# A change to a kernel

A Trainium2 kernel in raw Bass. Each change is traced through the code before it is run; then its result is given, and at the end why.

## The inputs

From the reference program:

~~~python
kernel_name = 'mk_xattn_ffn_d4_seqx_r8_612d60'
~~~

The reference program's inputs, by name, type and shape:

~~~text
x: float32 [8, 128, 128]
ctx_1024: float32 [8, 128, 128]
L0_xattn_wq_w: float32 [128, 128]
L0_xattn_wq_b: float32 [128]
L0_xattn_wk_w: float32 [128, 128]
L0_xattn_wk_b: float32 [128]
L0_xattn_wv_w: float32 [128, 128]
L0_xattn_wv_b: float32 [128]
L0_xattn_wo_w: float32 [128, 128]
L0_xattn_wo_b: float32 [128]
L0_ffn_Wg: float32 [128, 8]
L0_ffn_gamma: float32 [8, 128]
L0_ffn_beta: float32 [8, 128]
L0_ffn_W1: float32 [8, 128, 512]
L0_ffn_b1: float32 [8, 512]
L0_ffn_W2: float32 [8, 512, 128]
L0_ffn_b2: float32 [8, 128]
L1_xattn_Wk: float32 [128, 128]
L1_xattn_bk: float32 [128]
L1_xattn_Wv: float32 [128, 128]
L1_xattn_bv: float32 [128]
L1_xattn_Wq: float32 [16, 128, 128]
L1_xattn_bq: float32 [16, 128]
L1_xattn_Wo: float32 [2048, 128]
L1_xattn_bo: float32 [128]
L1_xattn_Wg: float32 [128, 512]
L1_xattn_bg: float32 [512]
L1_xattn_Wl: float32 [128, 512]
L1_xattn_bl: float32 [512]
L1_xattn_Wm: float32 [512, 128]
L1_xattn_bm: float32 [128]
L1_xattn_g1: float32 [128]
L1_xattn_b1: float32 [128]
L1_xattn_g2: float32 [128]
L1_xattn_b2: float32 [128]
L1_ffn_Wg: float32 [128, 16]
L1_ffn_bg: float32 [16]
L1_ffn_bias: float32 [16]
L1_ffn_W1: float32 [16, 128, 256]
L1_ffn_b1: float32 [16, 256]
L1_ffn_W2: float32 [16, 256, 128]
L1_ffn_b2: float32 [16, 128]
L2_xattn_Wq: float32 [128, 128]
L2_xattn_bq: float32 [128]
L2_xattn_Wk: float32 [128, 128]
L2_xattn_bk: float32 [128]
L2_xattn_Wv: float32 [128, 128]
L2_xattn_bv: float32 [128]
L2_xattn_Wo: float32 [128, 128]
L2_xattn_bo: float32 [128]
L2_ffn_router_w: float32 [8, 128]
L2_ffn_w_gate: float32 [8, 128, 512]
L2_ffn_w_up: float32 [8, 128, 512]
L2_ffn_w_down: float32 [8, 512, 128]
L3_xattn_w_sim: float32 [384]
L3_xattn_b_sim: float32 [1]
L3_xattn_W_qv: float32 [512, 128]
L3_xattn_b_qv: float32 [128]
L3_ffn_router_w: float32 [8, 128]
L3_ffn_router_b: float32 [8]
L3_ffn_w1: float32 [8, 128, 512]
L3_ffn_b1: float32 [8, 512]
L3_ffn_w2: float32 [8, 512, 128]
L3_ffn_b2: float32 [8, 128]
L3_ffn_gamma: float32 [128]
L3_ffn_beta: float32 [128]
~~~

## The kernel

This version passes the check below. Parts that the changes do not touch are left out, as marked.

~~~python
import concourse.bass as bass
from concourse import mybir
from contextlib import ExitStack
NB, P, D = 8, 128, 128
T = NB * P
H = 16
DH = D // H
E0, F0 = 8, 512
E1, F1 = 16, 256
E2, F2 = 8, 512
F3 = 512
FM = 512
# ... lines 13 to 17 left out
    at = 0
# ... lines 19 to 22 left out
_place(COLS, [("bq0", 1), ("bk0", 1), ("gamma0", E0), ("beta0", E0 + 1), ("b1_0", E0 * F0 // P),
              ("bk1", 1), ("bq1", H), ("bg1", FM // P), ("bl1", FM // P), ("b1_1", E1 * F1 // P),
              ("bq2", 1), ("bk2", 1), ("w1s", 1), ("w2s", 1), ("w3s", 1), ("b1_3", F3 // P)])
_place(ROWS, [("bv0", D), ("bo0", D), ("bv1", D), ("bo1", D), ("bm1", D), ("g1", D), ("be1", D),
# ... lines 27 to 37 left out
def pipelined(eng, order, groups, iterations, close):
    for stage, n, back in stages(order, groups, True, False):
        stage(0, n)
    close()
    if iterations > 1:
        with eng.Fori(1, iterations) as it:
            for stage, n, back in stages(order, groups, True, True):
                stage(it - back, n)
            close()
    for stage, n, back in stages(order, groups, False, True):
        stage(iterations - 1, n)
    close()
class Steps:
    def __init__(self, eng, sem):
        self.eng, self.sem, self.n = eng, sem, 0
# ... lines 53 to 55 left out
    def close(self):
# ... lines 57 to 60 left out
def build(nc, x_in, ctx_in, ctxT_in, cols_in, rows_in, sq_in, w0_in, w1q_in, w1o_in, w1m_in, w1_in,
# ... lines 62 to 69 left out
    with ctx:
        def sb(name, shape, dt=F32):
            return ctx.enter_context(nc.sbuf_tensor(name, shape, dt))
        def sem(name):
            return ctx.enter_context(nc.semaphore(name))
# ... lines 75 to 80 left out
        iv = sb("values_ctx", [P, NB, D])
        mv = sb("values_state", [P, NB, D])
        xm = iv
# ... lines 84 to 91 left out
        scratch = sb("scratch", [P, 10, 512])
        hT_all = sb("hidden", [P, 2, 4, 512])
        def part(at, **sizes):
            return scratch[:, at:at + 2, :].rearrange("p a (h t) -> p a h t", **sizes)
# ... lines 96 to 105 left out
        qmk = part(2, t=P)
        mva = part(4, t=D)
        heads = part(6, t=D)
        y_wide = scratch[:, 8, :]
        hT = hT_all
        normed = scratch[:, 4:8, :].rearrange("p (s a) t -> p s (a t)", s=2)
# ... lines 112 to 117 left out
        cw_wide = scratch[:, 0:4, :].rearrange("p (s a) t -> p s (a t)", s=2)
# ... lines 119 to 133 left out
        def head_part(pair, h):
            return pair[h // 8][:, h % 8 * D:(h % 8 + 1) * D]
        def head_group(raw, k):
            return raw[:, 8 * k:8 * k + 8, :].rearrange("p h d -> p (h d)")
# ... lines 138 to 144 stand in the diff
        mean_var = sb("mean_var", [P, NB, 2])
        var_eps = sb("var_eps", [P, NB])
        rstd = sb("rstd", [P, NB])
        neg_max = sb("neg_max", [P, 8, 4])
        neg_max8 = neg_max[:, :, :].rearrange("p (n a) i -> p n (a i)", a=2)
        UNITS = 2 * NB
# ... lines 151 to 156 stand in the diff
        self_arg = sb("self_arg", [P, 2, 4])
        self_exp = sb("self_exp", [P, 2, 4])
        self_w = sb("self_weight", [P, 2, 4])
        ranked = sb("ranked", [P, P + 8])
# ... lines 161 to 180 left out
        def col(name, i=0, n=1):
            at = COLS[name][0] + i
            return cols[:, bass.ds(at, n)] if not isinstance(at, int) else cols[:, at:at + n]
# ... lines 184 to 198 left out
        bank = [banks[i // 2][:, i % 2, :] for i in range(8)]
# ... lines 200 to 217 left out
        dve_steps = sem("dve_steps")
# ... lines 219 to 248 left out
        keptT_done = sem("keptT_done")
        v_kept_ready = sem("v_kept_ready")
        y_attn_done = sem("y_attn_done")
# ... lines 252 to 257 stand in the diff
        wide_probsT_ready = sem("wide_probsT_ready")
        qmk_ready = sem("qmk_ready")
        self_w_ready = sem("self_w_ready")
        mva_ready = sem("mva_ready")
# ... lines 262 to 264 left out
        headsT_ready = sem("headsT_ready")
# ... lines 266 to 342 left out
        class FFN:
            def __init__(self, experts, width, gated, first, bias, up_bias):
                self.E, self.FC, self.gated = experts, width // P, gated
                self.first, self.bias, self.up_bias = first, bias, up_bias
# ... lines 347 to 367 left out
        class Experts(FFN):
            def __init__(self, experts, width, gated, first, bias, before, cw_rows):
                super().__init__(experts, width, gated, first, bias, None)
# ... lines 371 to 429 left out
        def halves(eng, order, f, close, between={}, before_last=None, after_first=None):
# ... lines 431 to 535 left out
        def _(pool):
            st = Steps(pool, pool_steps)
            pool.memset(ident[:, :], 0.0).then_inc(st.sem, st.one())
            pool.memset(head_mask[:, :], 1.0).then_inc(st.sem, st.one())
            pool.memset(neg_half[:, :], -0.5).then_inc(st.sem, st.one())
            pool.memset(ones[:, :], 1.0).then_inc(st.sem, st.one())
# ... lines 542 to 689 left out
            def mlp_rows():
                pool.wait_ge(rows_wanted, 1)
                pool.sem_inc(rows_wanted, -1)
                pool.tensor_tensor(mv[:, :, :], xm[:, :, :], row_b("bm1"), ALU.add).then_inc(rows_added, 1)
                pool.tensor_tensor(x[:, :, :], x[:, :, :], row_b("be2"), ALU.add).then_inc(rows_added, 1)
# ... lines 695 to 703 left out
            def wide_attention():
                def self_products(it, n):
                    if n % 16 == 0:
                        pool.wait_ge(keys_ready, 3 + n // 16)
                    pool.wait_ge(qh_ready, n + 1)
                    tok = slice(n // 16 * 512, n // 16 * 512 + 512)
                    pool.tensor_tensor(scratch[:, 2 + n % 2, :], scratch[:, n % 2, :], qT[:, tok], ALU.mult)\
# ... lines 711 to 719 left out
                def add_row(it, n):
                    four = slice(0, 4) if n == 9 else slice(4, 8)
                    pool.tensor_tensor(xn[:, four, :], xn[:, four, :],
                                       row("bo1")[:, None, :].broadcast_to([P, 4, D]), ALU.add)\
# ... lines 724 to 742 left out
                pipelined(pool, [(lambda it, n: inverse_roots((0,)), (15,), 12), (self_values, range(32), 4),
# ... lines 744 to 748 left out
                          32, 1, st.close)
# ... lines 750 to 761 left out
            pool.memset(scratch[:, 8:10, :], 0.0).then_inc(st.sem, st.one())
# ... lines 763 to 777 left out
        def _(act):
            st = Steps(act, act_steps)
            def evacuate_transposed(dst, also=(), split=False, at=0):
                for half in range(2):
# ... lines 782 to 784 left out
                    act.activation(dst[:, tokens], bank[at + half][:, :], ACT.Copy).then_inc(st.sem, st.one())
                    if split:
                        act.activation(in_hi[:, 0, tokens], bank[at + half][:, :], ACT.Copy)\
# ... lines 788 to 794 left out
                st.close()
            def enter_halves(f, begun=False):
                def take(half):
# ... lines 798 to 801 left out
                    act.activation(in_hi[:, 0, tokens], source, ACT.Copy).then_inc(st.sem, st.one())
                    act.activation(xnT[:, tokens], source, ACT.Copy).then_inc(st.sem, st.one())
# ... lines 804 to 809 left out
            def enter_narrow(prune):
                for half in range(2):
                    tokens = slice(half * 512, (half + 1) * 512)
                    act.wait_ge(keys_projected, 2 * prune + half + 1)
                    act.activation(in_hi[:, 0, tokens], bank[2 + half][:, :], ACT.Identity,
                                   bias=col("bk2" if prune else "bk0")).then_inc(keys_rounded, 1)
                for half in range(2):
# ... lines 817 to 819 left out
                    act.activation(xnT[:, tokens], bank[half][:, :], ACT.Copy).then_inc(feat_ready, 1)
            def narrow_attention(prune):
                def exps(it, n):
                    act.wait_ge(neg_max_ready[prune], n + 1)
                    for i in range(8):
                        h = 8 * (n % 2) + i
                        act.activation(prob[:, n // 2 % 2, h, :], b8(n % (2 if prune else 3))[:, i, :], ACT.Exp,
                                       bias=neg_max8[:, n % 4, i:i + 1],
                                       accum_out=z[:, n // 2 % 2, h:h + 1]).then_inc(exps_done[prune], 1)
                def copy_first(it, n):
                    act.wait_ge(first_turned[prune], n + 1)
                    h = 8 * (n % 2)
                    act.activation(probT_all[n // 4 % 2][:, n // 2 % 2, h:h + 4, :], b4(6), ACT.Copy)\
                        .then_inc(first_copied[prune], 1)
                if prune:
                    pipelined(act, [(exps, range(UNITS), 1), (copy_first, range(UNITS), 2)], UNITS, 1, st.close)
                else:
                    pipelined(act, [(exps, range(UNITS), 1)], UNITS, 1, st.close)
            def round_heads():
                act.wait_ge(w1_attn_loaded, 32)
                for raw, hi in ((wq1, wq_hi), (wo1, wo_hi)):
                    for k in range(2):
                        act.activation(hi[k], head_group(raw, k), ACT.Copy).then_inc(attn_rounded, 1)
            def evacuate_context_keys():
                for half in range(2):
                    act.wait_ge(projected_act, half + 1)
                    act.activation(kT[:, half * 512:(half + 1) * 512], bank[2 + half][:, :], ACT.Identity,
                                   bias=col("bk1")).then_inc(keys_ready, 1)
            def evacuate_state_keys(it, half):
                act.wait_ge(projected_act, half + 3)
                act.activation(qT[:, half * 512:(half + 1) * 512], bank[2 + half][:, :], ACT.Identity,
                               bias=col("bk1")).then_inc(keys_ready, 1)
            def take_tokens(it, half):
# ... lines 853 to 855 left out
                act.activation(xnT[:, tokens], bank[4 + half][:, :], ACT.Copy).then_inc(feat_ready, 1)
                act.activation(in_hi[:, 0, tokens], bank[4 + half][:, :], ACT.Copy)\
                    .then_inc(input_hi_ready, 1)
            def wide_attention():
                def copy_probsT(it, n):
                    act.wait_ge(wide_probsT_done, n + 1)
                    act.activation(probT[:, 0, 4 * (n % 2):4 * (n % 2) + 4, :], b4(3), ACT.Copy)\
                        .then_inc(wide_probsT_ready, 1)
# ... lines 864 to 869 stand in the diff
                def exps(it, n):
                    act.wait_ge(wide_max_ready, n + 1)
                    for i in range(4):
                        act.activation(prob[:, 0, 4 * (n % 2) + i, :], b4(1 + n % 2)[:, i, :],
                                       ACT.Exp, bias=neg_max[:, n % 8, i:i + 1], scale=SC1,
                                       accum_out=z[:, 0, 4 * (n % 2) + i:4 * (n % 2) + i + 1])\
                            .then_inc(wide_probs_ready, 1)
                    act.activation(self_exp[:, n % 2, :], self_arg[:, n % 2, :], ACT.Exp)\
                        .then_inc(wide_probs_ready, 1)
# ... lines 879 to 886 stand in the diff
                act.activation(gap_exp[:, :], gap[:, :], ACT.Exp).then_inc(gap_exp_ready, 1)
            def ffn(f, enter=True, begun=False):
                tokens_in = enter_halves(f, begun) if enter else None
                def hidden(i, n):
                    half, e = n % 2, 2 * i + n // 2
                    for fc in range(f.FC):
# ... lines 893 to 896 left out
                        kw = {"bias": col(f.bias, e * f.FC + fc)} if f.bias else {}
# ... lines 898 to 902 left out
                halves(act, order, f, st.close, {2: router_exp} if f.E > 1 else {})
            def mixed(f):
                tokens_in = enter_halves(f)
                def first_layer(s, fc):
# ... lines 907 to 910 left out
                    kw = {"bias": col(f.bias, e * f.FC + fc)} if f.bias else {}
                    act.activation(h_full[:, j, :], bank[f.hidden_bank(s, fc)][:, :], f.first, **kw)\
                        .then_inc(first_ready, 1)
                def high_part(s, fc):
                    j = f.slot(s, fc)
                    act.wait_ge(weighted_ready, f.weighted_count(s, fc))
                    if f.gated:
                        act.activation(h_hi[:, j, :], bank[f.up_bank(s, fc)][:, :], ACT.Copy).then_inc(hi_ready, 1)
# ... lines 919 to 925 left out
                def round_first(e):
# ... lines 927 to 930 left out
                    act.activation(w_hi[:, e % 2, n], w_in[:, n], ACT.Copy).then_inc(w1_rounded, 1)
                def round_second(e):
# ... lines 933 to 937 left out
                    act.activation(w2_hi[:, e % 2, n], w_out[:, e % 2, n], ACT.Copy).then_inc(w2_rounded, 1)
                def copy_weights():
                    for half in range(2):
                        act.wait_ge(cw_turned, f.at["turned"] + half + 1)
                        act.activation(cwT[0:f.E, half * 512:(half + 1) * 512],
                                       bank[f.turned[half]][0:f.E, :], ACT.Copy).then_inc(cw_rows_ready, 1)
# ... lines 944 to 976 left out
                for half in range(2):
                    act.wait_ge(outputs_done, f.outputs_count(f.steps - 2 + half))
                    act.activation(y_feat[:, 4 * half:4 * half + 4, :], b4(f.sums[half]), ACT.Copy)\
# ... lines 980 to 983 left out
            for dst, half, at, done in ((xnT, 0, 4, feat_ready), (kT, 0, 6, feat_ready_dve),
# ... lines 985 to 987 left out
                act.activation(dst[:, half * 512:(half + 1) * 512], bank[at][:, :], ACT.Copy).then_inc(done, 1)
# ... lines 989 to 991 left out
            take_tokens(0, 0)
            evacuate_state_keys(0, 0)
# ... lines 994 to 1001 left out
            for g in range(2):
                act.wait_ge(x3_neg, 1)
                act.sem_inc(x3_neg, -1)
                for i in range(4):
                    b = 4 * g + i
                    act.activation(prob[:, 0, b, :], b4(g)[:, i, :], ACT.Exp,
                                   bias=neg_max[:, g, i:i + 1], accum_out=z[:, 0, b:b + 1])\
# ... lines 1009 to 1013 left out
            act.activation(batt2[:, :], batt[:, :], ACT.Exp, bias=bstat[:, 0:1],
# ... lines 1015 to 1019 left out
        def _(pe):
            def mm(o, l, rh, start=True, stop=True, **kw):
                return pe.matmul(o, l, rh, start=start, stop=stop, **kw)
            def transpose_half(half, src, at):
                pe.wait_ge(norm_tok_ready, 1)
                pe.sem_inc(norm_tok_ready, -1)
                for i in range(4):
                    t = pe.transpose(b4(at)[:, i, :], src[:, 4 * half + i, :], ident[:, :])
# ... lines 1028 to 1031 left out
            def project(weight, src, at, halves=(0, 1), done=projected):
                for half in halves:
                    mm(bank[at + half][:, :], weight, src[:, half * 512:(half + 1) * 512])\
                        .then_inc(done, 1)
            def project_tok(weight, src, at, halves=(0, 1)):
                for b in range(4 * halves[0], 4 * halves[-1] + 4):
                    m = mm(b4(at + b // 4)[:, b % 4, :], src[:, b * P:(b + 1) * P], weight)
                    if b % 4 == 3:
                        m.then_inc(projected, 1)
            def split_products(o, left, right, start, stop):
                mm(o, left(LOW), right(HIGH), start=start, stop=False)
                mm(o, left(HIGH), right(LOW), start=False, stop=False)
                return mm(o, left(HIGH), right(HIGH), start=False, stop=stop)
            def attention_output(prune, weight, half, at):
                pe.wait_ge(out_copied[prune], (2 if prune else 4) * (half + 1))
                for i in range(4):
                    b = 4 * half + i
                    m = mm(b4(at)[:, i, :], attT[:, b * P:(b + 1) * P], weight)
                m.then_inc(y_attn_done, 1)
            def narrow_attention(prune):
# ... lines 1052 to 1054 left out
                def scores(it, n):
# ... lines 1056 to 1065 left out
                    for left, right in ((q_b_lo, k_mask_hi), (q_b_hi, k_mask_lo), (q_b_hi, k_mask_hi)):
                        for g in range(2):
                            p = slice(32 * (2 * (n % 2) + g), 32 * (2 * (n % 2) + g) + 32)
                            m = mm(banks[n % slots][:, g, :], left[p, at, :],
# ... lines 1070 to 1072 left out
                def turn(it, n):
# ... lines 1074 to 1078 left out
                    for part, done in ((0, first_turned), (1, second_turned)):
# ... lines 1080 to 1083 left out
                        for i in range(4):
                            t = pe.transpose(b4(6 + part)[:, i, :],
                                             prob[:, n // 2 % 2, 8 * (n % 2) + 4 * part + i, :], ident[:, :])
                        t.then_inc(done[prune], 1)
                def head_outputs(o, source, turned, at):
                    for i in range(4):
                        for j in range(4):
                            h = 4 * j + i
                            m = mm(o[32 * j:32 * j + 32, :], source[:, at, h, :], turned[:, at, h, :],
                                   start=(i == 0), stop=(i == 3))
                    return m
                def values(it, n):
# ... lines 1096 to 1099 left out
                    pe.transpose(bank[7][:, 256:256 + P],
                                 r_wide[:, n // 2 % 4, :, :].rearrange("p h d -> p (h d)"), ident[:, :])
                    head_outputs(bank[7][:, 0:P], v_wide, probT_all[0], at).then_inc(out_done[prune], 1)
                def column_sums(it, n):
# ... lines 1104 to 1108 left out
                    for i in range(8):
                        own = slice(32 * (i % 4), 32 * (i % 4) + 32)
                        m = mm(bank[4 + n // 4 % 2][own, 0:P], inverse_column(n, i),
# ... lines 1112 to 1114 left out
                def turn_kept(it, n):
                    pe.wait_ge(kept_ready, n // 4 + 1)
                    pe.transpose(bank[4 + n // 4 % 2][:, P:2 * P], kept[:, :], ident[:, :])\
                        .then_inc(keptT_done, 1)
                def values_kept(it, n):
# ... lines 1120 to 1124 left out
                    for at in range(2):
                        pe.transpose(out_bank[:, at * P:at * P + P],
                                     r_wide[:, n // 4 % 2 * 2 + at, :, :].rearrange("p h d -> p (h d)"), ident[:, :])
# ... lines 1128 to 1139 left out
                if prune:
                    pipelined(pe, [(scores, range(UNITS), 0), (rest_queries, (0,), 0),
                                   (turn_kept, last, 4), (turn, range(UNITS), 2),
# ... lines 1143 to 1145 left out
                else:
                    pipelined(pe, [(scores, range(UNITS), 0), (rest_queries, (0,), 0),
                                   (values, range(1, UNITS, 2), 3), (turn, range(UNITS), 2),
                                   (first_output, (0,), 17)], UNITS, 1, lambda: None)
            def wide_attention():
                def queries(it, n):
                    h, tokens = n % 16, slice(n // 16 * 512, n // 16 * 512 + 512)
                    if n % 16 == 0:
                        pe.wait_ge(input_ready, 1)
                        pe.sem_inc(input_ready, -1)
                    if n == 0:
                        pe.wait_ge(attn_split, 1)
                    elif n == 8:
                        pe.wait_ge(attn_split, 3)
                    split_products(bank[0][:, :], lambda part: head_part((wq_lo, wq_hi)[part], h),
                                   lambda part: (in_lo, in_hi)[part][:, 0, tokens], True, True)\
                        .then_inc(heads_q_done, 1)
                def turn_state(it, n):
                    transpose_half(1, xn, 5)
                def state_rest(it, n):
                    pe.wait_ge(feat_ready, 1)
                    pe.sem_inc(feat_ready, -1)
                    project(w("wk1"), xnT, 2, (1,), projected_act)
# ... lines 1169 to 1182 stand in the diff
                        b = n // 16 * 4 + i
                        mm(b4(1 + n % 2)[:, i, :], qh[:, n % 2, i, :], kT[:, b * P:(b + 1) * P])
                def turn(it, n):
                    pe.wait_ge(wide_probs_ready, 5 * (n + 1))
                    if n == 20:
                        pe.wait_ge(y_read, 1)
                    for i in range(4):
                        t = pe.transpose(b4(3)[:, i, :], prob[:, 0, 4 * (n % 2) + i, :], ident[:, :])
                    t.then_inc(wide_probsT_done, 1)
                def values(it, n):
                    if n == 0:
                        pe.wait_ge(state_values_ready, 2)
                    pe.wait_ge(wide_probsT_ready, n + 1)
                    for i in range(4):
                        m = mm(b4(4)[:, i, :], probT[:, 0, 4 * (n % 2) + i, :], iv[:, n // 16 * 4 + i, :])
# ... lines 1198 to 1203 stand in the diff
                def output(it, n):
                    h = n % 16
                    if n == 0:
                        pe.wait_ge(attn_split, 2)
# ... lines 1208 to 1211 left out
                    pe.wait_ge(headsT_ready, n + 1)
# ... lines 1213 to 1217 left out
                def turn_sums(it, n):
                    pe.wait_ge(y_copied, 1 + n // 16)
                    for i in range(4):
                        t = pe.transpose(b4(3)[:, i, :], y_wide[:, i * P:(i + 1) * P], ident[:, :])
                    t.then_inc(y_turned, 1)
# ... lines 1223 to 1232 stand in the diff
                m.then_inc(router_done, 1)
            def turn_weights(experts):
                pe.wait_ge(cw_ready, 1)
# ... lines 1236 to 1240 left out
                for b in range(NB):
                    t = pe.transpose(b4(4 + b // 4)[0:experts, b % 4, :], cw[:, b, 0:experts], ident[:, :])
                t.then_inc(cwT_done, 1)
            def bias_products(b2, experts):
# ... lines 1245 to 1249 left out
                for b in range(NB):
                    m = mm(b4(4 + b // 4)[:, b % 4, :], cwT[0:experts, b * P:(b + 1) * P], b2[0:experts, :])
                m.then_inc(bias_done, 1)
            def ffn(f, b2=None, source=None, router=None):
# ... lines 1254 to 1284 left out
                def output(i, n):
# ... lines 1286 to 1293 left out
                    for t in range(4):
                        tokens = slice(t * P, (t + 1) * P)
                        for fc in range(f.FC):
                            m = mm(b4(f.output_bank(n))[:, t, :], hT[:, half, fc, tokens], f.w2(sub, fc),
# ... lines 1298 to 1308 left out
                if f.gated:
                    hidden(0, 0)
                    transpose_half(1, source, f.entry_bank(1))
                    output(0, 0)
                    hidden(0, 1)
                    routing()
                    output(0, 1)
                    return
                if f.E == 1:
# ... lines 1318 to 1320 left out
                    output(0, 0)
                    hidden(0, 1)
                    routing()
                    output(0, 1)
                    return
                halves(pe, [(hidden, range(4), 0), (output, range(4), 1)], f, lambda: None, {0: routing},
# ... lines 1327 to 1331 left out
            def mixed(f, b2, source, router):
# ... lines 1333 to 1373 left out
                def turn_weights():
# ... lines 1375 to 1378 left out
                    for half in range(2):
                        if f.gated and half == 1:
                            pe.wait_ge(outputs_read, f.read_count(0))
                        for i in range(4):
                            t = pe.transpose(b4(f.turned[half])[0:f.E, i, :], cw[:, 4 * half + i, 0:f.E],
                                             ident[:, :])
                        t.then_inc(cw_turned, 1)
                def plain_output(s):
# ... lines 1387 to 1400 left out
                    for t in range(4):
                        for fc in range(f.FC):
                            m = mm(b4(f.plain_banks[s])[:, t, :], h_full[:, f.slot(s, fc), t * P:(t + 1) * P],
                                   f.w2(sub, fc), start=(fc == 0), stop=(fc == f.FC - 1))
                    m.then_inc(outputs_done, 1)
                def output(s):
# ... lines 1407 to 1513 left out
            pe.transpose(bank[3][0:NB, 0:P], m_sim[:, :], ident[:, :]).then_inc(x3_mT, 1)
# ... lines 1515 to 1532 left out
            pe.transpose(bank[3][:, 256:256 + NB], batt[:, :], ident[0:NB, 0:NB]).then_inc(x3_bT, 1)
# ... lines 1534 to 1545 left out
        def _(dve):
            st = Steps(dve, dve_steps)
            def norm_stats(half, src, eps):
# ... lines 1549 to 1557 left out
                dve.tensor_scalar(var_eps[:, four], mean_var[:, four, 1], eps, None, ALU.add)\
# ... lines 1559 to 1561 left out
            def norm_apply(half, src, dst, give=None, gamma=None, shift=None, meanwhile=None):
# ... lines 1563 to 1573 left out
                for b in batches:
                    if gamma:
                        dve.scalar_tensor_tensor(dst[:, b, :], src[:, b, :], rstd[:, b:b + 1], shift(b),
                                                 ALU.mult, ALU.add).then_inc(st.sem, st.one())
# ... lines 1578 to 1591 left out
            def add_row_to_x(name):
                dve.tensor_tensor(x[:, :, :], x[:, :, :], row_b(name), ALU.add).then_inc(st.sem, st.one())
# ... lines 1594 to 1596 left out
            def copy_queries(prune, half):
                dve.wait_ge(projected, 1)
                dve.sem_inc(projected, -1)
                dve.tensor_scalar(qT[:, half * 512:(half + 1) * 512], bank[6 + half][:, :],
                                  col("bq2" if prune else "bq0"), SC0, ALU.add, ALU.mult)\
                    .then_inc(queries_ready, 1)
            def split_keys(prune):
                for half in range(2):
                    tokens = slice(half * 512, (half + 1) * 512)
                    dve.wait_ge(keys_rounded, 2 * prune + half + 1)
                    dve.scalar_tensor_tensor(in_lo[:, 0, tokens], bank[2 + half][:, :],
                                             col("bk2" if prune else "bk0"), in_hi[:, 0, tokens],
                                             ALU.add, ALU.subtract).then_inc(keys_split, 1)
            def copy_values(dst, at, bias, done=None):
                for half in range(2):
                    dve.wait_ge(projected, 1)
                    dve.sem_inc(projected, -1)
                    token, count = (done, 1) if done else (st.sem, st.one())
                    dve.tensor_tensor(dst[:, 4 * half:4 * half + 4, :], b4(at + half),
                                      row(bias)[:, None, :].broadcast_to([P, 4, D]), ALU.add)\
                        .then_inc(token, count)
            def attention_output(half, at):
# ... lines 1619 to 1624 left out
                dve.tensor_tensor(part, part, b4(at), ALU.add).then_inc(st.sem, st.one())
                norm_stats(half, x, 1e-5)
            def narrow_attention(prune):
                def maxima(it, n):
# ... lines 1629 to 1651 left out
                def scale_out(it, n):
                    dve.wait_ge(out_done[prune], n // 2 + 1)
                    at = n // 2 % 2
                    dve.tensor_copy(out_copy[:, at, :], bank[7][:, 0:P]).then_inc(st.sem, st.one())
                    dve.wait_ge(st.sem, st.n)
                    dve.tensor_tensor(attT[:, n // 2 * P:n // 2 * P + P], out_copy[:, at, :],
                                      bank[7][:, 256:256 + P], ALU.mult).then_inc(out_copied[prune], 1)
                def scale_kept(it, n):
                    dve.wait_ge(out_done[prune], n // 4 + 1)
                    out_bank = bank[4 + n // 4 % 2]
                    both = out_copy[:, :, :].rearrange("p b t -> p (b t)")
# ... lines 1663 to 1704 left out
                st.close()
                last = range(3, UNITS, 4)
                if prune:
                    pipelined(dve, [(pad, (0,), 0), (inverse_sums, range(UNITS), 2), (maxima, range(UNITS), 0),
# ... lines 1709 to 1711 left out
                                    (rank_second, last, 3)], UNITS, 1, st.close)
                else:
                    pipelined(dve, [(inverse_sums, range(UNITS), 2), (maxima, range(UNITS), 0),
                                    (rest_queries, (0,), 0), (scale_out, range(1, UNITS, 2), 3),
                                    (copy_both, range(UNITS), 2), (first_output, (0,), 17)], UNITS, 1, st.close)
# ... lines 1717 to 1726 stand in the diff
                        dve.sem_inc(projected, -1)
                        dve.tensor_tensor(mv[:, 4 * half:4 * half + 4, :], b4(4 + half),
                                          row("bv1")[:, None, :].broadcast_to([P, 4, D]), ALU.add)\
                            .then_inc(state_values_ready, 1)
                def second_tokens(it, n):
                    split_input(1)
                def low_headsT(it, n):
                    dve.wait_ge(headsT_hi_ready, n + 1)
                    dve.tensor_tensor(headsT_lo[:, n % 2, :], bank[5][:, :], headsT_hi32[:, n % 2, :],
# ... lines 1736 to 1742 stand in the diff
                    dve.tensor_tensor(m, m, own, ALU.max).then_inc(st.sem, st.one())
                    dve.wait_ge(st.sem, st.n)
                    dve.tensor_scalar(neg_max[:, n % 8, :], m, -SC1, None, ALU.mult).then_inc(st.sem, st.one())
                    dve.wait_ge(st.sem, st.n)
                    dve.scalar_tensor_tensor(self_arg[:, n % 2, :], own, SC1, neg_max[:, n % 8, :],
                                             ALU.mult, ALU.add).then_inc(wide_max_ready, 1)
                def weights(it, n):
# ... lines 1750 to 1752 left out
                    dve.tensor_tensor(total, z[:, 0, four], self_exp[:, n % 2, :], ALU.add)\
# ... lines 1754 to 1759 left out
                def heads_out(it, n):
                    dve.wait_ge(mva_ready, n + 1)
                    dve.wait_ge(pv_done, n + 1)
                    for i in range(4):
                        dve.scalar_tensor_tensor(heads[:, n % 2, i, :], b4(4)[:, i, :],
                                                 r[:, 0, 4 * (n % 4) + i:4 * (n % 4) + i + 1],
                                                 mva[:, n % 2, i, :], ALU.mult, ALU.add)\
                            .then_inc(heads_ready, 1)
                def residual(it, n):
# ... lines 1769 to 1773 left out
                    dve.tensor_tensor(att[:, four, :], xn[:, four, :], b4(3), ALU.add).then_inc(y_read, 1)
# ... lines 1775 to 1780 left out
                def variance(it, n):
# ... lines 1782 to 1785 left out
                    dve.tensor_scalar(var_eps[:, 0:4], mean_var[:, 0:4, 1], 1e-6, None, ALU.add)\
# ... lines 1787 to 1792 left out
                def scale(it, b):
# ... lines 1794 to 1797 left out
                    for i in (b, b + 1):
                        dve.scalar_tensor_tensor(xm[:, i, :], att[:, i, :], rstd[:, i:i + 1], row("be1"),
                                                 ALU.mult, ALU.add).then_inc(st.sem, st.one())
                    if b == 2:
# ... lines 1802 to 1810 stand in the diff
            def route(experts, biases, give=(), at=7):
                dve.wait_ge(router_done, 1)
                dve.sem_inc(router_done, -1)
                lg = logits[:, :, 0:experts]
# ... lines 1815 to 1818 left out
                for bias in biases:
                    dve.wait_ge(st.sem, st.n)
                    dve.tensor_tensor(lg, lg, row(bias)[:, None, :].broadcast_to([P, NB, experts]), ALU.add)\
# ... lines 1822 to 1837 left out
                dve.tensor_scalar(w_a[:, :], gap_exp[:, :], 1.0, None, ALU.add).then_inc(st.sem, st.one())
# ... lines 1839 to 1854 left out
                dve.tensor_tensor(cw[:, :, 0:experts], cw[:, :, 0:experts], cw_b[:, :, 0:experts], ALU.add)\
# ... lines 1856 to 1868 left out
            def add_biases():
                dve.wait_ge(bias_done, 1)
                dve.sem_inc(bias_done, -1)
                for half in range(2):
                    part = x[:, 4 * half:4 * half + 4, :]
                    dve.tensor_tensor(part, part, b4(4 + half), ALU.add).then_inc(st.sem, st.one())
# ... lines 1875 to 1882 left out
            def scaled_input(e, sub, halves=(0, 1)):
                for half in halves:
                    tokens = slice(half * 512, (half + 1) * 512)
                    for part in (in_hi, normed):
                        dve.tensor_scalar(part[:, sub, tokens], kT[:, tokens], col("gamma0", e),
                                          col("beta0", e), ALU.mult, ALU.add).then_inc(st.sem, st.one())
# ... lines 1889 to 1891 left out
            def ffn(f, finish, between={}, before_last=None):
                def gate(half, fc):
# ... lines 1894 to 1896 left out
                    dve.scalar_tensor_tensor(h, up, col(f.up_bias, fc), h, ALU.add, ALU.mult)\
# ... lines 1898 to 1900 left out
                def output(i, n):
# ... lines 1902 to 1908 left out
                order = [(output, range(4), 1)]
                if f is ffn0:
                    order.insert(0, (next_input, (0, 2), 0))
                st.close()
                if f.gated:
# ... lines 1914 to 1917 left out
                    output(0, 0)
                    before_last(gate)
                    output(0, 1)
                    return
                halves(dve, order, f, st.close, between, before_last)
            def combine(e, n, ps):
                for t in range(4):
                    b = 4 * (n % 2) + t
                    dve.scalar_tensor_tensor(x[:, b, :], ps[:, t, :], cw[:, b, bass.ds(e, 1)],
                                             x[:, b, :], ALU.mult, ALU.add).then_inc(st.sem, st.one())
            def mixed(f, biases):
# ... lines 1929 to 1933 left out
                def weigh(s, fc):
# ... lines 1935 to 1940 left out
                    else:
# ... lines 1942 to 1945 left out
                        dve.scalar_tensor_tensor(h if fc == 0 else source, source, col(f.bias, e * f.FC + fc),
                                                 cw_wide[:, e % 2, half * 512:(half + 1) * 512],
                                                 ALU.add, ALU.mult).then_inc(weighted_ready, 1)
# ... lines 1949 to 1962 left out
                st.close()
# ... lines 1964 to 1987 left out
            def add_sums(half):
# ... lines 1989 to 1991 left out
                dve.tensor_tensor(x[:, f_half, :], x[:, f_half, :], b4(half), ALU.add)\
                    .then_inc(st.sem, st.one())
                dve.wait_ge(st.sem, st.n)
            def residual_into(dst):
                def finish(e, n, ps):
                    part = dst[:, 4 * n:4 * n + 4, :]
                    dve.tensor_tensor(part, part, ps, ALU.add).then_inc(st.sem, st.one())
# ... lines 1999 to 2007 left out
            copy_values(iv, 4, "bv0", values_copied)
# ... lines 2009 to 2021 left out
            def weights0():
                route(E0, [], give=[cw_ready])
                dve.tensor_tensor(cw_sum[:, :], w_a[:, :], w_b[:, :], ALU.add).then_inc(st.sem, st.one())
                dve.wait_ge(st.sem, st.n)
                for b in range(NB):
                    dve.scalar_tensor_tensor(x[:, b, :], xn[:, b, :], cw_sum[:, b:b + 1], x[:, b, :],
                                             ALU.mult, ALU.add).then_inc(st.sem, st.one())
# ... lines 2029 to 2033 left out
            dve.wait_ge(input_ready, 2)
            dve.sem_inc(input_ready, -2)
            norm_apply(0, x, xn, norm_tok_ready)
            norm_stats(1, x, 1e-5)
            split_input(0)
            norm_apply(1, x, xn, norm_tok_ready)
            copy_values(iv, 6, "bv1")
            wide_attention()
            mlp_norm(1)
            dve.sem_inc(rows_wanted, 1)
            def first_block_norm(gate):
                norm_stats(0, mv, 1e-6)
                gate(1, 0)
# ... lines 2047 to 2069 left out
            copy_values(iv, 4, "bv2", values_copied)
# ... lines 2071 to 2080 left out
            def add_features(banks):
                dve.wait_ge(st.sem, st.n)
                for half in range(2):
# ... lines 2084 to 2086 left out
                    dve.tensor_tensor(part, part, b4(banks + half), ALU.add).then_inc(st.sem, st.one())
# ... lines 2088 to 2092 left out
            dve.tensor_scalar(qT[:, :], xnT[:, :], col("w3s"), col("w2s"), ALU.mult, ALU.add)\
# ... lines 2094 to 2118 left out
            dve.tensor_tensor(m_sim[:, :], m_sim[:, :], bank[2][:, 0:NB], ALU.add)\
                .then_inc(st.sem, st.one())
            dve.wait_ge(st.sem, st.n)
            dve.tensor_scalar(m_sim[:, :], m_sim[:, :], row("bsim"), None, ALU.add)\
# ... lines 2123 to 2173 left out
            dve.tensor_tensor(mv[:, :, :], xn[:, :, :], row_b("b2_3"), ALU.add).then_inc(st.sem, st.one())
# ... lines 2175 to 2180 left out
def kernel(**inputs):
# ... lines 2182 to 2189 left out
    def weights(a):
# ... lines 2191 to 2205 left out
    sq = np.concatenate([
# ... lines 2207 to 2209 left out
        weights(g["L3_xattn_W_qv"][None])[0]], axis=1)
    arrays = {
# ... lines 2212 to 2215 left out
        "w0_in": np.concatenate([g["L0_ffn_W1"], weights(g["L0_ffn_W2"])], axis=2),
# ... lines 2217 to 2232 left out
~~~

## The check

Each version is built for the chip and then run in the instruction-level simulator with its race detector on. The run must end, and the outputs must be finite and agree with the reference within bounds. A version can fail by a data race, a semaphore race, a deadlock, NaN or inf, wrong values, a read of memory that it has not written, or a refusal by the build. The simulator fills memory that was never written with NaN and refuses most reads of bytes that still belong to an earlier tile.

## Change 1, to the kernel above

~~~diff
--- before.py
+++ after.py
@@ -138,7 +138,7 @@
         b2_0 = sb("b2_0", [E0, D])
         b2_1 = sb("b2_1", [E1, D])
         ident = sb("identity", [P, P])
-        ones = sb("ones", [P, 1])
+        ones = sb("ones", [P, 32])
         neg_half = sb("neg_half", [P, NB])
         expert_no = sb("expert_number", [P, E1])
         stats = sb("stats", [P, NB, 6])
@@ -151,6 +151,7 @@
         r_wide = sb("inverse_sums_wide", [P, 4, H, DH])
         r_spread = scratch[:, 8:10, :].rearrange("p a t -> p (a t)")
         out_copy = sb("att_unscaled", [D, 2, P])
+        own_copy = out_copy
         row_max = sb("row_max", [P, 2, 4])
         z = sb("exp_sums", [P, 2, H])
         r = sb("inverse_sums", [P, 2, H])
@@ -252,6 +253,8 @@
         heads_q_done = sem("heads_q_done")
         qh_ready = sem("qh_ready")
         wide_scores_done = sem("wide_scores_done")
+        own_sums_done = sem("own_sums_done")
+        own_sums_copied = sem("own_sums_copied")
         wide_max_ready = sem("wide_max_ready")
         wide_probs_ready = sem("wide_probs_ready")
         wide_probsT_done = sem("wide_probsT_done")
@@ -864,6 +867,14 @@
                 def round_headsT(it, n):
                     act.wait_ge(headsT_done, n + 1)
                     act.activation(headsT_hi[:, n % 2, :], bank[5][:, :], ACT.Copy).then_inc(headsT_hi_ready, 1)
+                def queries(it, n):
+                    act.wait_ge(heads_q_done, n + 1)
+                    act.activation(scratch[:, n % 2, :], bank[0][:, :], ACT.Identity, bias=col("bq1", n % 16))\
+                        .then_inc(qh_ready, 1)
+                def copy_own(it, n):
+                    act.wait_ge(own_sums_done, n + 1)
+                    act.activation(own_copy[:, n % 2, :], bank[7][:, n % 2 * P:n % 2 * P + P], ACT.Copy)\
+                        .then_inc(own_sums_copied, 1)
                 def copy_sums(it, n):
                     act.wait_ge(wo_done, 1 + n // 16)
                     act.activation(y_wide, bank[6][:, :], ACT.Copy).then_inc(y_copied, 1)
@@ -879,8 +890,9 @@
                 def enter_mlp(it, n):
                     enter_halves(mlp1)
                 pipelined(act, [(take_tokens, (1,), 0), (evacuate_state_keys, (1,), 0), (enter_mlp, (0,), 35),
-                                (round_headsT, range(32), 5), (copy_probsT, range(32), 3),
-                                (exps, range(32), 2), (copy_sums, (15, 31), 6)], 32, 1, st.close)
+                                (copy_probsT, range(32), 3), (exps, range(32), 2), (copy_own, range(32), 1),
+                                (queries, range(32), 0), (round_headsT, range(32), 4),
+                                (copy_sums, (15, 31), 6)], 32, 1, st.close)
             def router_exp():
                 act.wait_ge(gap_ready, 1)
                 act.sem_inc(gap_ready, -1)
@@ -1169,14 +1181,17 @@
                     project_tok(w("wv1"), xnT, 4, (0,))
                     pe.wait_ge(keys_ready, 4)
                     project_tok(w("wv1"), xnT, 4, (1,))
-                def self_scores(it, n):
+                def own_sums(it, n):
                     if n > 0:
                         pe.wait_ge(wide_max_ready, n)
                     pe.wait_ge(qmk_ready, n + 1)
                     for i in range(4):
-                        at = 4 * (n % 2) + i
-                        m = mm(bank[7][:, at:at + 1], qmk[:, n % 2, i, :], ones[:, :])
-                    m.then_inc(wide_scores_done, 1)
+                        m = mm(bank[7][32 * i:32 * i + 32, n % 2 * P:n % 2 * P + P], ones[:, :], qmk[:, n % 2, i, :])
+                    m.then_inc(own_sums_done, 1)
+                def turn_own(it, n):
+                    pe.wait_ge(own_sums_copied, n + 1)
+                    pe.transpose(bank[7][:, 256 + n % 2 * P:256 + n % 2 * P + P], own_copy[:, n % 2, :], ident[:, :])\
+                        .then_inc(wide_scores_done, 1)
                 def scores(it, n):
                     pe.wait_ge(qh_ready, n + 1)
                     for i in range(4):
@@ -1198,6 +1213,8 @@
                     m.then_inc(pv_done, 1)
                 def turn_heads(it, n):
                     pe.wait_ge(heads_ready, 4 * (n + 1))
+                    if n > 0:
+                        pe.wait_ge(headsT_ready, n)
                     for i in range(4):
                         t = pe.transpose(b4(5)[:, i, :], heads[:, n % 2, i, :], ident[:, :])
                     t.then_inc(headsT_done, 1)
@@ -1223,10 +1240,11 @@
                 def enter_mlp(it, n):
                     pe.wait_ge(wide_max_ready, 32)
                     transpose_half(0, iv, mlp1.entry_bank(0))
-                pipelined(pe, [(queries, range(32), 0), (turn_state, (0,), 0), (self_scores, range(32), 1),
-                               (output, range(32), 6), (turn_heads, range(32), 4), (values, range(32), 3),
-                               (turn_sums, (15, 31), 7), (turn, range(32), 2), (scores, range(32), 0),
-                               (state_rest, (0,), 1), (enter_mlp, (0,), 34)], 32, 1, lambda: None)
+                pipelined(pe, [(queries, range(32), 0), (turn_state, (0,), 0), (own_sums, range(32), 1),
+                               (output, range(32), 6), (turn_heads, range(32), 4), (turn_own, range(32), 1),
+                               (values, range(32), 3), (turn_sums, (15, 31), 7), (turn, range(32), 2),
+                               (scores, range(32), 0), (state_rest, (0,), 1), (enter_mlp, (0,), 34)],
+                          32, 1, lambda: None)
             def route(weight, experts, src, at=7):
                 for b in range(NB):
                     m = mm(bank[at][:, b * experts:(b + 1) * experts], src[:, b * P:(b + 1) * P], weight)
@@ -1717,10 +1735,6 @@
             def mlp_norm(half, *args):
                 norm_half(half, att, xm, 1e-6, norm_tok_ready, "g1", lambda b: row("be1"), *args)
             def wide_attention():
-                def queries(it, n):
-                    dve.wait_ge(heads_q_done, n + 1)
-                    dve.tensor_scalar(scratch[:, n % 2, :], bank[0][:, :], col("bq1", n % 16), None, ALU.add)\
-                        .then_inc(qh_ready, 1)
                 def state_values(it, n):
                     for half in range(2):
                         dve.wait_ge(projected, 1)
@@ -1736,7 +1750,7 @@
                                       ALU.subtract).then_inc(headsT_ready, 1)
                 def maxima(it, n):
                     dve.wait_ge(wide_scores_done, n + 1)
-                    own = bank[7][:, 4 * (n % 2):4 * (n % 2) + 4]
+                    own = bank[7][:, 256 + n % 2 * P:256 + n % 2 * P + P:32]
                     m = row_max[:, n % 2, :]
                     dve.tensor_reduce(m, b4(1 + n % 2), X_AX, ALU.max).then_inc(st.sem, st.one())
                     dve.wait_ge(st.sem, st.n)
@@ -1802,9 +1816,9 @@
                         dve.wait_ge(st.sem, st.n)
                         dve.sem_inc(norm_tok_ready, 1)
                 st.close()
-                pipelined(dve, [(low_headsT, range(32), 5), (heads_out, range(32), 4), (weights, range(32), 3),
-                                (queries, range(32), 0), (state_values, (0,), 2), (maxima, range(32), 1),
-                                (second_tokens, (0,), 2), (residual, (15, 31), 7),
+                pipelined(dve, [(heads_out, range(32), 4), (weights, range(32), 3), (state_values, (0,), 2),
+                                (maxima, range(32), 1), (low_headsT, range(32), 4), (second_tokens, (0,), 2),
+                                (residual, (15, 31), 7),
                                 (lambda it, n: split_input(0), (0,), 37),
                                 (statistics, (0, 2), 23), (variance, (0,), 26), (centre, (0, 2), 27),
                                 (scale, (0, 2), 30)], 32, 1, st.close)
~~~

### Trace

1. Hunks in order.
 - `ones` grows from [P,1] to [P,32].
 - `own_copy` becomes a second name for `out_copy` [D,2,P].
 - Two semaphores are added, `own_sums_done` and `own_sums_copied`.
 - ACT gains `queries` (reads bank 0, writes scratch 0/1, increments `qh_ready`) and `copy_own` (bank 7 to `own_copy`).
 - The ACT order becomes take_tokens, evacuate_state_keys, enter_mlp, copy_probsT 3, exps 2, copy_own 1, queries 0, round_headsT 4, copy_sums 6.
 - PE `self_scores` becomes `own_sums` plus `turn_own`, both in bank 7.
 - `turn_heads` gains a wait on `headsT_ready`.
 - The PE order gains `turn_own` with lag 1.
 - DVE loses `queries`, and `maxima` reads bank 7 with step 32.
 - The DVE order moves `low_headsT` to lag 4, after `maxima`.

2. Shapes of `own_sums`. The stationary operand is `ones` [128,32] and the moving operand is `qmk[:, n%2, i, :]` [128,128]. The output is 32 partitions from 32i and 128 columns. Start partitions 0/32/64/96 are legal column tiles, and 128 fp32 columns fit a bank. Each partition of strip i holds sum i per token. The transpose gives [token, 32i+j], so columns 256, 288, 320, 352 (n even) or 384, 416, 448, 480 (n odd) hold the four sums. The slice in `maxima` names exactly those, and 512 is its exclusive end. Values are right.

3. Do the `start=True` writes destroy data? The Trainium skill's PSUM page says that `first_mm` clears bits over the bank and quadrants, not data. Nothing in bank 7 accumulates across these instructions, so the older columns survive.

4. Bank 7 in steady state, n=5. `own_sums(5)` waits `wide_max_ready` >= 5, so `maxima(4)` has finished with `own`. `copy_own(4)` was awaited by `turn_own(4)`, earlier on PE. `turn_own(5)` waits `own_sums_copied` >= 6. `maxima(5)` waits `wide_scores_done` >= 6. PE, ACT and DVE therefore alternate on the bank. Closed.

5. Slots. `queries(n)` on ACT overwrites scratch n%2. PE `scores(n-2)` precedes PE `queries(n)`. Pool's read for n-2 is covered by `own_sums(n-2)` waiting `qmk_ready` n-1, also before PE `queries(n)`. Bank 0 is rewritten by PE `queries(n)` after `scores(n-1)` waited `qh_ready` >= n, so the ACT read has ended. `own_copy` slot n%2 is rewritten by `copy_own(n)` only after `own_sums(n)`, which follows `turn_own(n-2)` on PE.

6. Bank 5. ACT `round_headsT(n)` reads, then DVE `low_headsT(n)` waits `headsT_hi_ready`, then `turn_heads(n+1)` waits `headsT_ready` >= n+1. With lag 4 for both readers, `turn_heads(4)` at trip 8 needs count 4, given by `low_headsT(3)` at trip 7. This wait can be met.

7. Removing DVE `queries` also removes an order. Before, `qh_ready` 1 came from DVE after `copy_values(iv, 6, "bv1")`, which reads banks 6 and 7. Now it comes from ACT. Does anything else hold `own_sums(0)`, the first write of bank 7, behind that read? Its printed chain includes `qmk_ready` 1, `keys_ready` 3, `qh_ready` 1, `heads_q_done` 1, `input_ready` (from `split_input(0)`, seemingly) and `norm_tok_ready` (from `norm_apply(1, ...)`). Both DVE steps stand before the copy. On PE `state_values_ready` is awaited only in `values(0)` at trip 3. No printed edge orders the pair, so a possible race stands, subject to the unseen PE and Pool preludes.

8. Now the first trips of the queues. The body of `stages` is left out. Its use fixes the meaning: item n with lag d runs at trip n+d in list order. PE `enter_mlp` with lag 34 waits `wide_max_ready` 32, given by `maxima(31)` at trip 32, which agrees.
 Trip 0, PE: `queries(0)`, `turn_state(0)`, `scores(0)` (waits `qh_ready` 1).
 Trip 0, ACT: `queries(0)` gives `qh_ready` 1. This trip completes.

9. Trip 1 on PE, in list order: `queries(1)`, `own_sums(0)`, `turn_own(0)`, `scores(1)`, `state_rest(0)`. `turn_own(0)` begins with `pe.wait_ge(own_sums_copied, n + 1)`, that is >= 1. `state_rest`, at the end of the trip, holds `project(w("wk1"), xnT, 2, (1,), projected_act)`.

10. Trip 1 on ACT, in list order: `take_tokens(1)`, `evacuate_state_keys(1)`, `copy_own(0)`, `queries(1)`. `evacuate_state_keys(1)` begins with `act.wait_ge(projected_act, half + 3)`, that is >= 4. Can the count be 4 already? Context halves give 1 and 2 (`half + 1` in `evacuate_context_keys`), and state half 0 gives 3 (`evacuate_state_keys(0, 0)`). The fourth is state half 1, projected from `xnT` tokens 512 onward, which `take_tokens(1)` fills from bank 5 after `turn_state`. The printed source of that increment is `state_rest(0)`.

11. The cycle follows. ACT stands at `projected_act` >= 4 with 3 present. PE must reach `state_rest(0)` to raise it, but stands at `own_sums_copied` >= 1 with 0 present. Only `copy_own(0)` raises that, and it sits behind the ACT wait. Could PE pass by reordering? The TensorE page of the Trainium skill allows only LDWEIGHTS to be pulled ahead, while matmuls stay in program order, and a queued semaphore wait is not skipped. A second link closes too: `scores(1)` needs `qh_ready` 2 from ACT `queries(1)`, also behind the same wait.

12. Did the earlier form avoid this? PE trip 1 then needed `qmk_ready` 1 and `qh_ready` 2, from Pool and DVE. The first ACT product PE needed was from `exps(0)` at trip 2. PE therefore reached `state_rest(0)` while ACT was blocked. Moving `queries` to ACT and adding `copy_own` created the dependency.

13. Remaining. The growth of `ones` is 124 bytes per partition; the space total cannot be formed. Any other users of `ones[:, :]` would lie in omitted lines. `out_copy` belongs to the narrow attentions, outside this phase in the printed order.

14. Weighing: the cycle of step 11 involves only in-order queues and holds on every schedule. The race of step 7 is possible and rests partly on unseen preludes, though a detector could report it just before the stall. The forecast is a hang at trip 1 of wide attention, with PE in `turn_own(0)` and ACT in `evacuate_state_keys(1)`.

Verdict before the run: it deadlocks (chance of passing: 3 in 100).

### Result

The version failed with a data race.

~~~text
PsumBankConflict: PSUM bank conflict (core 0): PE WRITE(banks3) and the earlier DVE READ(banks3) both use PSUM bank 7, partitions 0-31, and nothing orders them: the earlier instruction is DVE instruction #353 and engine PE is only synchronized with DVE instructions through #351.
Prior Instruction I-8373 : DVE TensorTensor out=[dt.float32@values_ctx_set+512:[[1024, 128], [1, 512]]] in=[dt.float32@banks3_set+512:[[1024, 128], [1, 512]], dt.float32@rows_set+256:[[1953, 128], [0, 4], [1, 128]]] op=AluOpType.add  update:S[dve_steps]++1
Current Instruction I-3975 :  PE Matmult wait:S[qmk_ready]>=1 out=[dt.float32@banks3_set+512:[[1024, 32], [1, 128]]] in=[dt.float32@scratch_set+1024:[[5120, 128], [1, 128]], dt.float32@ones_set:[[32, 128], [1, 32]]] start_tensor_calc=True stop_tensor_calc=True tile_size=(128, 32) tile_position=(0, 0) 
~~~

## Trying a fix

Step 7 names this race: DVE #353 is the bank 7 half of `copy_values(iv, 6, "bv1")`, PE's matmul is `own_sums(0)`, synchronized only through #351. PE needs both copies counted. Steps 10 and 11 found the hidden cycle; `evacuate_state_keys(1)` must follow ACT `queries(1)`.

~~~diff
--- before.py
+++ after.py
@@ -256,4 +256,5 @@
         own_sums_done = sem("own_sums_done")
         own_sums_copied = sem("own_sums_copied")
+        own_bank_free = sem("own_bank_free")
         wide_max_ready = sem("wide_max_ready")
         wide_probs_ready = sem("wide_probs_ready")
@@ -890,7 +891,8 @@
                 def enter_mlp(it, n):
                     enter_halves(mlp1)
-                pipelined(act, [(take_tokens, (1,), 0), (evacuate_state_keys, (1,), 0), (enter_mlp, (0,), 35),
+                pipelined(act, [(take_tokens, (1,), 0), (enter_mlp, (0,), 35),
                                 (copy_probsT, range(32), 3), (exps, range(32), 2), (copy_own, range(32), 1),
-                                (queries, range(32), 0), (round_headsT, range(32), 4),
+                                (queries, range(32), 0), (evacuate_state_keys, (1,), 0),
+                                (round_headsT, range(32), 4),
                                 (copy_sums, (15, 31), 6)], 32, 1, st.close)
             def router_exp():
@@ -1185,4 +1187,6 @@
                     if n > 0:
                         pe.wait_ge(wide_max_ready, n)
+                    else:
+                        pe.wait_ge(own_bank_free, 2)
                     pe.wait_ge(qmk_ready, n + 1)
                     for i in range(4):
@@ -2052,5 +2056,5 @@
             split_input(0)
             norm_apply(1, x, xn, norm_tok_ready)
-            copy_values(iv, 6, "bv1")
+            copy_values(iv, 6, "bv1", own_bank_free)
             wide_attention()
             mlp_norm(1)
~~~

`own_sums(0)` now waits for both copies, which need nothing from wide attention. At trip 1 ACT runs `copy_own(0)` and `queries(1)` before `projected_act` >= 4, so PE passes `turn_own(0)` and `scores(1)`, reaches `state_rest(0)` and raises that count. One more semaphore is used, and the two copies no longer count in `dve_steps`. Other uses of `ones`, if any, and orders lost in left-out lines, remain the main risk; a pass is likely. Chance of passing: 80 in 100.

The patched version passed the check.

The run confirms that, with both edits in, the race is gone and wide attention completes; the patched version was not run on a chip. The wait for `own_bank_free` cures the race by adding the missing order. Neither edit was run alone, so the move of `evacuate_state_keys` rests on the trace's cycle, not on a run. No part of the change is given up: `own_sums(0)` waits once for the copies.

## Why change 1 failed

The deciding rule is in the message and in the Trainium skill's PSUM page: two engines on one bank and quadrant need an order. Before the change, DVE's in-order queue gave it: `queries(0)` stood behind the copies, and its `qh_ready` increment released Pool's product and so the bank 7 write.

The second rule is that an in-order engine must not wait for a count that its peer raises only after work queued behind that wait.

On a chip nothing arbitrates. Overlap raises `PSUM_COLLISION` and spoils reads, and an early write also replaces projected values not yet copied. No chip run shows how often.

The trace in hindsight. Step 14 went wrong. Step 7 had found the exact pair and the lost order, yet step 14 ranked it below the hang as "possible" and resting "partly on unseen preludes". It favoured the hang because that "holds on every schedule", as if the race needed an unlucky one. The check asks only whether something orders the two accesses. Step 9's own list puts `own_sums(0)` before `turn_own(0)` on PE, so the unordered write is met before PE can stall. On the printed lines, the missing edge and that list favoured the race; only an order in the left-out preludes could have spoken against it.

The cycle of steps 9 to 11 holds in the printed code. It is likely a real second fault, but no run shows it: the race stopped the first run, and the patched version, which cures the race by the wait for `own_bank_free`, also removes the cycle by putting `evacuate_state_keys` after `copy_own` and `queries`.

Step 12 has a false sentence: `exps(0)` was not the first ACT product that PE needed. In trip 1 `state_rest(0)` already waits `feat_ready` from `take_tokens(1)`, and later `keys_ready` >= 4 from `evacuate_state_keys(1)`. Its conclusion survives, because `take_tokens(1)` stands ahead of the ACT wait and the `keys_ready` wait comes after the projection that raises `projected_act`.

To carry over. When a stage moves to another engine, list the earlier instructions on its old queue that its semaphore increment also vouched for, and find a new edge for each PSUM bank or SBUF region reused behind it. Between a missing order and a deadlock, compare their places in the queue order before ranking them.
